# A change to a kernel

A Trainium2 kernel in raw Bass for eight cores. Each change is traced through the code before it is run; then its result is given, and at the end why.

## The inputs

From the reference program:

~~~python
kernel_name = 'mk_macaron_d2_jaxref_r8_d034b1'
~~~

The reference program's inputs, by name, type and shape, before any split over the cores:

~~~text
L0_attn_x: float32 [8, 256, 128]
L0_attn_Wqkv: float32 [384, 128]
L0_attn_Wproj: float32 [128, 128]
L0_attn_bproj: float32 [128]
L0_ffn_norm_g: float32 [128]
L0_ffn_norm_b: float32 [128]
L0_ffn_slot_g: float32 [128]
L0_ffn_slot_b: float32 [128]
L0_ffn_scale: float32 [1]
L0_ffn_slot_embeds: float32 [16, 64, 128]
L0_ffn_Wg: float32 [16, 128, 256]
L0_ffn_bg: float32 [16, 256]
L0_ffn_Wu: float32 [16, 128, 256]
L0_ffn_bu: float32 [16, 256]
L0_ffn_Wd: float32 [16, 256, 128]
L0_ffn_bd: float32 [16, 128]
L1_attn_Wq: float32 [128, 128]
L1_attn_Wk: float32 [128, 128]
L1_attn_Wv: float32 [128, 128]
L1_attn_Wo: float32 [128, 128]
L1_attn_bo: float32 [128]
L1_attn_proj: float32 [16, 32, 8]
L1_ffn_w1_w: float32 [512, 128]
L1_ffn_w1_s: float32 [512]
L1_ffn_w2_w: float32 [512, 128]
L1_ffn_w2_s: float32 [512]
L1_ffn_h1_w: float32 [512, 512]
L1_ffn_h1_s: float32 [512]
L1_ffn_h2_w: float32 [512, 512]
L1_ffn_h2_s: float32 [512]
L1_ffn_w3_w: float32 [128, 512]
L1_ffn_w3_s: float32 [128]
~~~

## The kernel

This version passes the check below. Parts that the changes do not touch are left out, as marked.

~~~python
from contextlib import ExitStack
import concourse.bass as bass
import concourse.mybir as mybir
import numpy as np
ALU = mybir.AluOpType
ACT = mybir.ActivationFunctionType
F32 = mybir.dt.float32
F32R = mybir.dt.float32r
BF16 = mybir.dt.bfloat16
I32 = mybir.dt.int32
U16 = mybir.dt.uint16
AX_X = mybir.AxisListType.X
AX_XY = mybir.AxisListType.XY
P = 128
CORES, SEQ, D = 8, 256, 128
PER = SEQ // P
EXPERTS, SLOTS, FE = 16, 64, 256
NSLOT = EXPERTS * SLOTS
ST = NSLOT // P
BANKS_L = ST // 2
EW = 3 * FE
W_BIAS, W_DOWN, PAIR = 2 * EW, 2 * EW + 2 * FE, 2 * EW + 2 * FE + D
HEADS, HD = 16, 8
FEAT = 32
HF = HEADS * FEAT
FG = HF // P
HG = HEADS // FG
QK_BANKS = ((0, 6), (1, 3))
NORM_BANK = (3, 2, 3, 3)
PHI_BANK = ((0, 1), (4, 5))
VA = HG * HD + HG
HID = 512
HK = HID // P
W12, H1 = 2 * HID, 2 * HID + HK * HID
H2 = H1 + HK * HID
FFW = H2 + HK * D
LOW = H2 // ST
LN_EPS = 1e-5
ATT_EPS = 1e-6
QK_SCALE = HD ** -0.5
MIXTURE_TILES = 13056
SLOT_BANK = ((2, 6), (3, 7))
DISP_BANK = (4, 5, 6, 4)
SUM_BANK = (7, 5, 7, 5)
ROWS_BY = ("PPAA", "VVAA")
TOKENS = PER * D
CHECKS_LA = 2
CHECKS_M1 = (0, 1, 2, 3, 4, 5)
CHECKED = 6
LEAD = 4
WARM = {"start": 14, "tokens": 6, "rows": 4, "slots": 2, "m0": 10, "la_kv": 2, "la_sums": 3, "la": 0, "m1": 10, "f0": 4, "fa_sums": 3, "fa": 8}
STAGES = ("m0", "la", "m1", "f0", "fa", "f1")
BEFORE = dict(zip(STAGES, ("ld",) + STAGES[:-1]))
LN_TOTALS = dict(moments=2 * PER, var=PER, rstd=PER, centred=PER, z0=1, z1=1, zturned=PER)
MOE_TOTALS = dict(
    zt0=1, zt1=1, affine=1, z_full=1, logits=BANKS_L, max_s=BANKS_L, exp=ST, rz=1, disp_turned=BANKS_L,
    disp_a=BANKS_L // 2, disp_b=BANKS_L // 2, slots=BANKS_L, slots_t=BANKS_L, max_part=PER, max_turned=1, negmax_n=1, shifted=BANKS_L,
    comb=BANKS_L, gate_up=ST, biased=ST, gelu=ST, hmid=ST, hturned=ST, hmid_t=ST, down=ST, eout=ST, combined=PER, zcol=PER)
FFN_TOTALS = dict(
    zhi=PER, zlo=PER, gate=HK, up=HK, silu=HK, mixed=HK, hidden0=HK, hidden1=HK, whole1=HK, whole2=HK, last=PER,
    **{f"{part}{layer}": HK for part in ("hi", "lo") for layer in range(2)})
TOTALS = {"m1": MOE_TOTALS, "f1": FFN_TOTALS}
EARLY = {}
LATE = {}
def columns(table, parts):
    at = 0
    for name, width in parts:
        table[name] = slice(at, at + width)
        at += width
    return at
N_EARLY = columns(EARLY, (("ident", P), ("norm_g", 1), ("norm_b", 1), ("slot_g", 1), ("slot_b", 1), ("scale", 1)))
N_LATE = columns(LATE, (("wqkv", 3 * D), ("wproj", D), ("headmask", D), ("bproj", D), ("bo", D), ("fw", 4 * D),
                        ("wqk_rows", 2 * D), ("proj_bd", HF), ("featmask", VA), ("ffn_s", 4 * HK), ("w3_s", D), ("headcols", HEADS)))
def as32(ap):
    return ap.bitcast(F32)
def build(nc, ins, out):
    with ExitStack() as ctx:
        def sb(name, shape, dtype=F32, scope=ctx):
            return scope.enter_context(nc.sbuf_tensor(name, shape, dtype))
        sems = {}
        def sem(name):
            stage, _, what = name.partition("_")
            if stage in STAGES and what in LN_TOTALS:
                name = f"ln_{what}"
            elif stage in ("m0", "m1", "f0", "f1") and what != "x":
                name = f"{stage[0]}_{what}"
            if name not in sems:
                sems[name] = ctx.enter_context(nc.semaphore(name))
            return sems[name]
        def earlier(name):
            stage, _, what = name.partition("_")
            if stage in STAGES and what in LN_TOTALS:
                return sum(LN_TOTALS[what] for before in STAGES[:STAGES.index(stage)] if what != "centred" or before not in ("m0", "fa"))
            return TOTALS[stage][what] if stage in TOTALS and what != "x" else 0
        def reached(name, value):
            return sem(name), value + earlier(name)
        class Steps:
            def __init__(self, name):
                self.sem, self.n = sem(name), earlier(name)
            def step(self):
                self.n += 1
                return self.sem, 1
        first = sb("first", [P, TOKENS + N_EARLY])
        x = first[:, 0:TOKENS].rearrange("p (i d) -> p i d", i=PER)
# ... lines 105 to 120 left out
        ffw = sb("ffw", [P, FFW])
# ... lines 122 to 134 left out
        gate_up = sb("gate_up", [P, LEAD, 2 * FE], F32, moe)
# ... lines 136 to 144 left out
        gate = sb("gate", [P, 2, FE], F32, moe)
# ... lines 146 to 172 left out
        fa_o = sb("fa_o", [P, PER, D], F32, fav)
        fa_ot = sb("fa_ot", [P, SEQ], F32, fav)
        fav.close()
        beyond = ExitStack()
        sb("mixture_tiles", [P, MIXTURE_TILES], F32, beyond)
        experts = ExitStack()
        wx = sb("wx", [P, ST, PAIR], F32, experts)
        experts.close()
        ffn = ExitStack()
        fz_hi = sb("fz_hi", [P, SEQ], F32R, ffn)
        fz_lo = sb("fz_lo", [P, SEQ], F32R, ffn)
        silu_out = sb("silu_out", [P, HK, SEQ], F32, ffn)
        act_whole = sb("act_whole", [P, 3, HK, SEQ], F32, ffn)
        act_hi = sb("act_hi", [P, 2, HK, SEQ], F32R, ffn)
        act_lo = sb("act_lo", [P, 2, HK, SEQ], F32R, ffn)
        ffn.close()
        beyond.close()
        ps = ctx.enter_context(nc.psum_tensor("ps", [P, 8, 512], F32))
        block = ctx.enter_context(nc.Block())
        def half(i):
            return slice(i * P, i * P + P)
        def lt(name):
            return late[:, LATE[name]]
        def early_col(name):
            return early[:, EARLY[name]]
        slot_rows = disp[:].rearrange("p k i n -> p (k i n)")[:, 0:NSLOT].rearrange("p (t d) -> p t d", t=ST)
        SH = ST // 2
        def rows_of(h, engine):
            return [h * SH + j for j in range(SH) if ROWS_BY[h][j] == engine]
        @block.sync
        def _(sp):
            for h in range(2):
                sp.dma_start(slot_rows[:, h * SH:h * SH + SH, :].rearrange("p t d -> p (t d)"), ins["slot_embeds"][h])\
                    .then_inc(sem(f"ld_slots{h}"), 16)
            for t in range(ST):
                sp.dma_start(wx[:, t, :], ins["wx"][t]).then_inc(sem(f"ld_pair{t}"), 16)
                if t == 0:
                    sp.dma_start(norm_rows[:], ins["norm_rows"]).then_inc(sem("ld_rows"), 16)
            sp.dma_start(late[:], ins["late"]).then_inc(sem("ld_late"), 16)
            sp.dma_start(ffw[:], ins["ffw"]).then_inc(sem("ld_ffw"), 16)
            view = out.rearrange("(t p) d -> p t d", p=P)
            sp.wait_ge(sem("f1_x"), 1)
            sp.dma_start(view[:, 0, :], x[:, 0, :]).then_inc(sem("stored"), 16)
            sp.wait_ge(sem("stored"), 16 * PER)
        @block.gpsimd
        def _(pool):
            def reciprocal_deviation(st):
                pool.wait_ge(*reached(f"{st}_var", PER))
                pool.tensor_tensor(rstd[st][:], var[st][:], half_power[:, 0:PER], ALU.pow).then_inc(sem(f"{st}_rstd"), PER)
            def affine_rows(st):
                gain, bias = (norm_rows[:, k * D:k * D + D].unsqueeze(1).broadcast_to([P, PER, D]) for k in range(2))
                if st == "m0":
                    pool.wait_ge(sem("ld_rows"), 16)
                    pool.wait_ge(sem("slot_normV1"), 2)
                for i in range(PER):
                    pool.wait_ge(*reached(f"{st}_z{i}", 1))
                pool.tensor_tensor(z_gained[:], z[st][:], gain, ALU.mult).then_inc(sem(f"{st}_affine"), 1)
                pool.wait_ge(*reached(f"{st}_affine", 1))
                pool.tensor_tensor(z_full[:], z_gained[:], bias, ALU.add).then_inc(sem(f"{st}_z_full"), 1)
            def with_bias(st, k, name):
                pool.wait_ge(sem(f"{BEFORE[st]}_x"), PER)
                if k == 0:
                    pool.wait_ge(sem("ld_late"), 16)
                pool.tensor_tensor(x_bias[:, k], x[:], lt(name).unsqueeze(1).broadcast_to([P, PER, D]), ALU.add)\
                    .then_inc(sem(f"{st}_xbias"), 1)
            pool.memset(half_power[:], -0.5).then_inc(sem("pool_const"), 1)
# ... lines 239 to 242 left out
            def slot_deviation(h):
                pool.wait_ge(sem("slot_var"), h + 1)
                cut = slice(h * SH, h * SH + SH)
                pool.tensor_tensor(slot_r[:, 1, cut], slot_r[:, 0, cut], half_power[:, 0:SH], ALU.pow).then_inc(sem("slot_rstd"), 1)
            def slot_norms(h):
                pool.wait_ge(sem("slot_shift"), h + 1)
                for t in rows_of(h, "P"):
                    pool.tensor_scalar(slot_rows[:, t, :], slot_rows[:, t, :], slot_r[:, 1, t:t + 1], slot_stat[:, t, 0:1], ALU.mult, ALU.add)\
                        .then_inc(sem(f"slot_normP{h}"), 1)
# ... lines 252 to 256 left out
            pool.wait_ge(sem("ld_late"), 16)
            pool.dma_start(ffw_hi[:], ins["ffw"][:, 0:H2]).then_inc(sem("ffw_hi"), 16)
            reciprocal_deviation("la")
            for i in range(PER):
# ... lines 261 to 269 left out
        def _(pe):
            def turn(dst, src):
                return pe.transpose(dst, src, ident)
            def keep_clock(bank, n):
                for _ in range(n):
                    pe.matmul(ps[:, bank, :], zeros[:, 0:P], zeros[:], start=True, stop=True, skip_group_check=True)
            def turn_tokens(st, banks):
                for i in range(PER):
                    pe.wait_ge(*reached(f"{st}_z{i}", 1))
                    turn(ps[:, banks[i], 0:P], z[st][:, i, :])\
                        .then_inc(sem(f"{st}_zturned"), 1)
            def turn_slot_rows(h):
                for j in range(SH):
                    who = ROWS_BY[h][j]
                    pe.wait_ge(sem(f"slot_norm{who}{h}"), ROWS_BY[h][:j + 1].count(who))
                    mm = turn(ps[:, SLOT_BANK[h][j // 2], half(j % 2)], slot_rows[:, h * SH + j, :])
                    if j % 2:
                        mm.then_inc(sem("slot_turned"), 1)
            def moe_tensor(st):
# ... lines 289 to 303 left out
                for k in range(BANKS_L):
                    if st == "m0":
                        if k == 2:
                            keep_clock(7, WARM["slots"])
                            turn_slot_rows(1)
                        pe.wait_ge(sem("slot_tV" if k % 2 else "slot_tA"), k // 2 + 1)
                    if st == "m1" and k == 3:
                        pe.wait_ge(sem("qk_feat"), 2)
# ... lines 312 to 316 left out
                def dispatch_ready(k):
                    pe.wait_ge(*reached(f"{st}_disp_b" if k < 2 else f"{st}_disp_a", k % 2 + 1))
                def turn_dispatch(k):
                    pe.wait_ge(*reached(f"{st}_exp", 2 * k + 2))
                    if k == 3:
                        dispatch_ready(0)
                    for i in range(PER):
                        for h in range(2):
                            mm = turn(ps[:, DISP_BANK[k], i * SEQ + h * P:i * SEQ + h * P + P], disp_t[:, 2 * k + h, half(i)])
                    mm.then_inc(sem(f"{st}_disp_turned"), 1)
                def slots(k):
                    dispatch_ready(k)
                    if k == 0:
                        pe.wait_ge(*reached(f"{st}_z_full", 1))
                    if k >= 2:
                        pe.wait_ge(*reached(f"{st}_slots_t", k - 1))
                    for i in range(PER):
                        mm = pe.matmul(ps[:, SUM_BANK[k], 0:2 * P], z_full[:, i, :], disp[:, k, i, :], start=i == 0, stop=i == PER - 1)
                    mm.then_inc(sem(f"{st}_slots"), 1)
# ... lines 336 to 357 left out
                def gate_and_up(t):
                    pe.wait_ge(*reached(f"{st}_slots_t", BANKS_L if t == 1 else t // 2 + 1))
                    if t >= 2:
                        pe.wait_ge(*reached(f"{st}_biased", t - 1))
                    if st == "m0":
                        pe.wait_ge(sem(f"ld_pair{t}"), 16)
                    for e in range(2):
                        mm = pe.matmul(ps[e * SLOTS:e * SLOTS + SLOTS, 4 + t % 2, :], slots_t[:, t * P + e * SLOTS:t * P + e * SLOTS + SLOTS],
                                       wx[:, t, e * EW:e * EW + 2 * FE], start=True, stop=True)
                    mm.then_inc(sem(f"{st}_gate_up"), 1)
                def turn_hidden(t):
                    pe.wait_ge(*reached(f"{st}_hmid", t + 1))
                    if t < 2:
                        pe.wait_ge(*reached(f"{st}_comb", t + 1))
                    else:
                        pe.wait_ge(*reached(f"{st}_hmid_t", t - 1))
                    for f in range(2):
                        mm = turn(ps[:, t % 2, half(f)], hmid[:, t % 2, half(f)])
                    mm.then_inc(sem(f"{st}_hturned"), 1)
# ... lines 377 to 418 left out
            def linear_attention_tensor(st):
# ... lines 420 to 422 left out
                for i in range(PER):
                    pe.wait_ge(sem(f"{st}_zt"), i + 1)
                    pe.matmul(ps[:, 2 + i, 0:D], la_zt[:, half(i)], wqkv[:, D:2 * D], start=True, stop=True).then_inc(sem(f"{st}_keys"), 1)
                pe.matmul(ps[:, 1, 0:SEQ], wqkv[:, 0:D], la_zt[:], start=True, stop=True).then_inc(sem(f"{st}_queries"), 1)
                for i in range(PER):
                    mm = pe.matmul(ps[:, 7, half(i)], la_zt[:, half(i)], wqkv[:, 2 * D:3 * D], start=True, stop=True)
                mm.then_inc(sem(f"{st}_values"), 1)
                pe.wait_ge(sem("den_rows"), 3)
                for i in range(PER):
                    pe.matmul(ps[:, 4 + i, 0:D + HEADS], den_rows[:, 0:P], den_rows[:, P:], start=True, stop=False, skip_group_check=True)
                pe.wait_ge(sem(f"{st}_v"), 1)
                pe.wait_ge(sem("la_ones"), 1)
# ... lines 435 to 439 left out
                pe.wait_ge(sem(f"{st}_qfeat"), 1)
                pe.wait_ge(sem(f"{st}_kv"), 2)
                for i in range(PER):
                    pe.matmul(ps[:, 4 + i, 0:D + HEADS], la_feat[:, 1, half(i)], la_kv[:], start=False, stop=True, skip_group_check=True)\
                        .then_inc(sem(f"{st}_sums"), 1)
                keep_clock(0, WARM["la_sums"])
                for i in range(PER):
                    pe.wait_ge(sem(f"{st}_o"), i + 1)
                    turn(ps[:, 2 + i, 0:P], la_o[:, i, :]).then_inc(sem(f"{st}_oturned"), 1)
                for i in range(PER):
                    pe.wait_ge(sem(f"{st}_ot"), i + 1)
                    pe.matmul(ps[:, 7 * i, 0:D], la_ot[:, half(i)], lt("wproj"), start=True, stop=True).then_inc(sem(f"{st}_projected"), 1)
                for k, bank in QK_BANKS:
                    pe.matmul(ps[:, bank, :], lt("wqk_rows")[:, k * D:k * D + D], lt("proj_bd"), start=True, stop=True).then_inc(sem("qk_feat_ps"), 1)
                keep_clock(1, WARM[st])
            def ffn_tensor(st):
                def network(exact):
                    w = ffw_hi if exact else ffw
                    view = (lambda ap: ap) if exact else as32
                    turn_tokens(st, (6, 7))
                    pe.wait_ge(*reached(f"{st}_zhi", PER))
                    for o in range(HK):
                        for bank, block in ((o, o), (4 + o, HK + o)):
                            pe.matmul(ps[:, bank, 0:SEQ], w[:, half(block)], view(fz_hi[:]), start=True, stop=False, skip_group_check=True)
                        pe.wait_ge(*reached(f"{st}_zlo", PER))
                        for bank, block, name in ((o, o, "gate"), (4 + o, HK + o, "up")):
                            pe.matmul(ps[:, bank, 0:SEQ], w[:, half(block)], view(fz_lo[:]), start=False, stop=True, skip_group_check=True)\
                                .then_inc(sem(f"{st}_{name}"), 1)
                    for layer in range(2):
                        def product(k, part, o):
                            at = (W12, H1)[layer] + k * HID + o * P
                            return pe.matmul(ps[:, 4 * layer + o, 0:SEQ], w[:, at:at + P], view(part[:, layer, k, :]),
                                             start=k == 0 and part is act_hi, stop=k == HK - 1 and part is act_lo, skip_group_check=True)
                        first = ((0, "hi"), (0, "lo"), (1, "hi")) if layer == 0 else ((0, "hi"), (1, "hi"), (0, "lo"))
                        for k, name in first + ((1, "lo"), (2, "hi"), (2, "lo")):
                            pe.wait_ge(*reached(f"{st}_{name}{layer}", k + 1))
                            for o in range(HK):
                                if (k, name) == (0, "hi"):
                                    pe.wait_ge(*reached(f"{st}_silu" if layer == 0 else f"{st}_mixed", o + 1))
                                product(k, act_hi if name == "hi" else act_lo, o)
                        pe.wait_ge(*reached(f"{st}_hi{layer}", HK))
                        pe.wait_ge(*reached(f"{st}_lo{layer}", HK))
                        for o in range(HK):
                            product(HK - 1, act_hi, o)
                            product(HK - 1, act_lo, o).then_inc(sem(f"{st}_hidden{layer}"), 1)
                if st == "f0":
                    pe.wait_ge(sem("inexact"), 1)
                    pe.wait_ge(sem("ffw_hi"), 16)
                any_low = pe.value_load(inexact[:], min_val=0, max_val=1)
                with pe.If(any_low != 0):
                    network(False)
                with pe.If(any_low == 0):
                    network(True)
                if st == "f0":
                    pe.wait_ge(sem("w3_scaled"), 1)
                for k in range(HK):
                    pe.wait_ge(*reached(f"{st}_whole2", k + 1))
                    for i in range(PER):
                        mm = pe.matmul(ps[:, i, 0:D], act_whole[:, 2, k, half(i)], ffw[:, H2 + k * D:H2 + k * D + D], start=k == 0, stop=k == HK - 1)
                        if k == HK - 1:
                            mm.then_inc(sem(f"{st}_last"), 1)
                if st != "f1":
                    keep_clock(2, WARM[st])
            def favor_tensor(st):
                fw = lt("fw")
                def transposed(k, tokens, bank):
                    pe.matmul(ps[:, bank, tokens], fw[:, k * D:k * D + D], fa_zt[:, tokens], start=True, stop=True).then_inc(sem(f"{st}_qk"), 1)
                def features(a):
                    pe.matmul(ps[:, 4 + a, :], fa_zt[:, half(a % 2)], qk_feat[:, a // 2, :], start=True, stop=True).then_inc(sem(f"{st}_xw"), 1)
                def norms(k, tiles):
                    for i in tiles:
                        for r in range(2):
                            at = i * P + r * 64
                            mm = pe.matmul(ps[r * 64:r * 64 + 64, NORM_BANK[2 * k + i], i * HEADS:i * HEADS + HEADS], fa_sq[:, k, at:at + 64],
                                           lt("headcols"), start=True, stop=True)
                    mm.then_inc(sem(f"{st}_norms"), 1)
                turn_tokens(st, (6, 7))
                pe.wait_ge(sem(f"{st}_zt"), 1)
                transposed(0, half(0), 0)
                features(0)
# ... lines 520 to 526 left out
                for i in range(PER):
                    mm = pe.matmul(ps[:, 1, half(i)], fa_zt[:, half(i)], fw[:, 2 * D:3 * D], start=True, stop=True)
                mm.then_inc(sem(f"{st}_vrows"), 1)
                norms(0, (1,))
# ... lines 531 to 539 left out
                for i in range(PER):
                    pe.matmul(ps[:, 2, 0:FG * VA], fa_eps[:], va[:, i, :], start=i == 0, stop=False, skip_group_check=True)
                for i in range(PER):
                    pe.wait_ge(sem(f"{st}_exp"), i + 1)
                    for g in range(FG):
                        for r in range(2):
                            at = g * P + r * 64
                            mm = pe.matmul(ps[r * 64:r * 64 + 64, 2, g * VA:g * VA + VA], fa_phi[:, i, at:at + 64],
                                           fa_v[:, i, g, :], start=False, stop=i == PER - 1, skip_group_check=True)
# ... lines 549 to 556 left out
                for i in range(PER):
                    for side in range(2):
                        pe.wait_ge(sem(f"{st}_phit{side}"), i + 1)
                    for g in range(FG):
                        for r in range(2):
# ... lines 562 to 568 left out
                for i in range(PER):
                    pe.wait_ge(sem(f"{st}_ot"), i + 1)
                    pe.matmul(ps[:, 4 + i, 0:D], fa_ot[:, half(i)], fw[:, 3 * D:4 * D], start=True, stop=True).then_inc(sem(f"{st}_projected"), 1)
                keep_clock(3, WARM[st])
            for st in STAGES:
                {"m": moe_tensor, "l": linear_attention_tensor, "f": ffn_tensor}[st[0]](st) if st != "fa" else favor_tensor(st)
        @block.scalar
        def _(act):
            def second_scaled(st):
                act.wait_ge(*reached(f"{st}_centred", PER))
                act.wait_ge(*reached(f"{st}_rstd", PER))
                act.mul(z[st][:, 1, :], z[st][:, 1, :], rstd[st][:, 1:2]).then_inc(sem(f"{st}_z1"), 1)
            ffw_low = ffw[:, 0:H2].bitcast(U16).rearrange("p (c h) -> p c h", h=2)[:, :, 0]
            def low_halves(u):
                if u > 0:
                    act.wait_ge(sem("inexact_sum"), u)
                act.activation(differs[:], ffw_low[:, u * LOW:u * LOW + LOW], ACT.Copy, accum_out=inexact_sum[:, u:u + 1])\
                    .then_inc(sem("inexact_sum"), 1)
            def moe_scalar(st):
                def exponentials(k):
                    act.wait_ge(*reached(f"{st}_max_s", k + 1))
                    for h in range(2):
                        t = 2 * k + h
                        act.activation(disp_t[:, t, :], ps[:, k, h * SEQ:h * SEQ + SEQ], ACT.Exp, bias=negmax_s[:, t:t + 1],
                                       accum_out=zsum_s[:, t:t + 1]).then_inc(sem(f"{st}_exp"), 1)
                def dispatch(k):
                    act.wait_ge(*reached(f"{st}_disp_turned", k + 1))
                    act.copy(disp[:, k].rearrange("p i n -> p (i n)"), ps[:, DISP_BANK[k], :]).then_inc(sem(f"{st}_disp_a"), 1)
                def slots_out(k):
                    act.wait_ge(*reached(f"{st}_slots", k + 1))
                    act.copy(slots_t[:, 2 * k * P:2 * k * P + 2 * P], ps[:, SUM_BANK[k], 0:2 * P]).then_inc(sem(f"{st}_slots_t"), 1)
                def combine_weights(k):
                    act.wait_ge(*reached(f"{st}_shifted", k + 1))
                    act.activation(comb[:, 2 * k:2 * k + 2, :].rearrange("p t n -> p (t n)"), ps[:, k, :], ACT.Exp).then_inc(sem(f"{st}_comb"), 1)
# ... lines 603 to 607 left out
                def slot_norms(h):
                    act.wait_ge(sem("slot_shift"), h + 1)
                    for t in rows_of(h, "A"):
                        act.activation(slot_rows[:, t, :], slot_rows[:, t, :], ACT.Identity, bias=slot_stat[:, t, 0:1], scale=slot_r[:, 1, t:t + 1])\
                            .then_inc(sem(f"slot_normA{h}"), 1)
                def slots_turned_out(h):
                    act.wait_ge(sem("slot_turned"), 2 * h + 1)
                    act.activation(slot_t[:, h * 512:h * 512 + 2 * P], ps[:, SLOT_BANK[h][0], 0:2 * P], ACT.Identity,
                                   bias=slot_col[:, 1:2], scale=slot_col[:, 0:1]).then_inc(sem("slot_tA"), 1)
                def tokens_out(i):
                    act.wait_ge(*reached(f"{st}_zturned", i + 1))
                    act.activation(zt[:, half(i)], ps[:, 4 + i, 0:P], ACT.Identity, bias=early_col("norm_b"), scale=early_col("norm_g"))\
                        .then_inc(sem(f"{st}_zt{i}"), 1)
# ... lines 621 to 641 left out
                def gelu(t):
                    act.wait_ge(*reached(f"{st}_biased", t + 1))
                    if t >= 2:
                        act.wait_ge(*reached(f"{st}_hmid", t - 1))
                    act.activation(gate[:, t % 2, :], gate_up[:, t % LEAD, 0:FE], ACT.Gelu).then_inc(sem(f"{st}_gelu"), 1)
                gelu(0)
                for t in range(ST):
# ... lines 649 to 653 left out
                    act.copy(hmid_t[:, t % 2, :], ps[:, t % 2, 0:FE]).then_inc(sem(f"{st}_hmid_t"), 1)
                    if st == "m1" and t in CHECKS_M1:
                        low_halves(CHECKS_LA + CHECKS_M1.index(t))
                if st == "m1":
                    act.preload_act_table(ACT.Silu)
                else:
                    act.preload_act_table(ACT.Exp)
            def linear_attention_scalar(st):
# ... lines 662 to 667 left out
                    act.activation(la_exp[:, 0, half(i)], ps[:, 2 + i, 0:D], ACT.Exp).then_inc(sem(f"{st}_kexp"), 1)
                act.wait_ge(sem(f"{st}_queries"), 1)
                act.activation(la_exp[:, 1, :], ps[:, 1, 0:SEQ], ACT.Exp).then_inc(sem(f"{st}_qexp"), 1)
                act.wait_ge(sem(f"{st}_values"), 1)
                act.copy(la_v[:, :, 0:D], ps[:, 7, 0:SEQ].rearrange("p (i c) -> p i c", i=PER)).then_inc(sem(f"{st}_v"), 1)
                for i in range(PER):
                    act.wait_ge(sem(f"{st}_oturned"), i + 1)
                    act.copy(la_ot[:, half(i)], ps[:, 2 + i, 0:P]).then_inc(sem(f"{st}_ot"), 1)
                act.wait_ge(sem("ld_ffw"), 16)
                for u in range(CHECKS_LA):
                    low_halves(u)
                for k, bank in QK_BANKS:
                    act.wait_ge(sem("qk_feat_ps"), k + 1)
                    act.mul(qk_feat[:, k, :], ps[:, bank, :], QK_SCALE).then_inc(sem("qk_feat"), 1)
            def ffn_scalar(st):
                second_scaled(st)
                for i in range(PER):
                    act.wait_ge(*reached(f"{st}_zturned", i + 1))
                    act.copy(fz_hi[:, half(i)], ps[:, 6 + i, 0:P]).then_inc(sem(f"{st}_zhi"), 1)
                scales = lt("ffn_s")
                def silu(o):
                    act.wait_ge(*reached(f"{st}_gate", o + 1))
                    act.activation(silu_out[:, o, :], ps[:, o, 0:SEQ], ACT.Silu, scale=scales[:, o:o + 1]).then_inc(sem(f"{st}_silu"), 1)
                def rounded(o):
                    act.wait_ge(*reached(f"{st}_mixed", o + 1))
                    act.copy(act_hi[:, 0, o, :], act_whole[:, 0, o, :]).then_inc(sem(f"{st}_hi0"), 1)
                for o in range(HK - 1):
                    silu(o)
                rounded(0)
                silu(HK - 1)
                for o in range(1, HK):
                    rounded(o)
                act.preload_act_table(ACT.Gelu)
                for layer in range(2):
                    for o in range(HK):
                        act.wait_ge(*reached(f"{st}_hidden{layer}", o + 1))
                        scale = scales[:, (2 + layer) * HK + o:(2 + layer) * HK + o + 1]
                        if layer == 0:
                            act.activation(act_hi[:, 1, o, :], ps[:, o, 0:SEQ], ACT.Gelu, scale=scale).then_inc(sem(f"{st}_hi1"), 1)
                        act.activation(act_whole[:, layer + 1, o, :], ps[:, 4 * layer + o, 0:SEQ], ACT.Gelu, scale=scale)\
                            .then_inc(sem(f"{st}_whole{layer + 1}"), 1)
                if st == "f0":
                    act.preload_act_table(ACT.Exp)
            def favor_scalar(st):
                for i in range(PER):
                    act.wait_ge(*reached(f"{st}_zturned", i + 1))
                    act.copy(fa_zt[:, half(i)], ps[:, 6 + i, 0:P]).then_inc(sem(f"{st}_zt"), 1)
                for n, (k, tokens, bank) in enumerate(((0, half(0), 0), (0, half(1), 1), (1, slice(0, SEQ), 0))):
                    act.wait_ge(sem(f"{st}_qk"), n + 1)
                    act.activation(fa_sq[:, k, tokens], ps[:, bank, tokens], ACT.Square, scale=QK_SCALE * 0.5 ** 0.5).then_inc(sem(f"{st}_sq"), 1)
                def exponentials(tiles):
                    for a in tiles:
                        act.wait_ge(sem(f"{st}_sub"), a + 1)
                        act.activation(fa_phi[:, a, :], fa_phi[:, a, :], ACT.Exp, scale=rstd[st][:, a % PER:a % PER + 1]).then_inc(sem(f"{st}_exp"), 1)
                for i in range(PER):
                    act.wait_ge(*reached(f"{st}_rstd", i + 1))
                exponentials((0,))
                act.wait_ge(sem(f"{st}_vrows"), 1)
                for i in range(PER):
                    act.mul(fa_v[:, i, :, 0:HG * HD], ps[:, 1, half(i)].rearrange("p (g d) -> p g d", g=FG), rstd[st][:, i:i + 1])\
                        .then_inc(sem(f"{st}_v"), 1)
                exponentials((1,))
                exponentials(range(PER, 2 * PER))
                for i in range(PER):
                    act.wait_ge(sem(f"{st}_phi_turned"), 2 * i + 1)
                    act.activation(fa_phit[:, i, 0:FG // 2].rearrange("p g n -> p (g n)"), ps[:, PHI_BANK[i][0], 0:2 * P], ACT.Identity, bias=fa_eps[:, 0:1])\
                        .then_inc(sem(f"{st}_phit0"), 1)
                act.preload_act_table(ACT.Silu)
                for i in range(PER):
                    act.wait_ge(sem(f"{st}_oturned"), i + 1)
                    act.copy(fa_ot[:, half(i)], ps[:, i, 0:P]).then_inc(sem(f"{st}_ot"), 1)
            for st in STAGES:
                {"m": moe_scalar, "l": linear_attention_scalar, "f": ffn_scalar}[st[0]](st) if st != "fa" else favor_scalar(st)
            act.wait_ge(sem("f1_x"), PER)
            act.dma_start(out.rearrange("(t p) d -> p t d", p=P)[:, 1, :], x[:, 1, :]).then_inc(sem("stored"), 16)
        @block.vector
        def _(dve):
            def normalise(st):
                go = Steps(f"{st}_moments")
                for i in range(PER):
                    dve.wait_ge(sem(f"{BEFORE[st]}_x"), i + 1)
                    dve.bn_stats(bn[st][:, i, :], x[:, i, :]).then_inc(*go.step())
                for i in range(PER):
                    dve.wait_ge(go.sem, go.n - PER + 1)
                    dve.bn_aggr(mom[st][:, i, :], bn[st][:, i, :]).then_inc(*go.step())
                dve.wait_ge(go.sem, go.n)
                a, b = (1.0 + LN_EPS, LN_EPS * LN_EPS) if st[0] == "m" else (1.0, LN_EPS)
                dve.tensor_scalar(var[st][:], mom[st][:, :, 1], a, b, ALU.mult, ALU.add).then_inc(sem(f"{st}_var"), PER)
                for i in range(PER):
                    dve.tensor_scalar(z[st][:, i, :], x[:, i, :], mom[st][:, i, 0:1], None, ALU.subtract).then_inc(sem(f"{st}_centred"), 1)
            def first_scaled(st):
                dve.wait_ge(*reached(f"{st}_centred", 1))
                dve.wait_ge(*reached(f"{st}_rstd", PER))
                dve.tensor_scalar(z[st][:, 0, :], z[st][:, 0, :], rstd[st][:, 0:1], None, ALU.mult).then_inc(sem(f"{st}_z0"), 1)
            def features_centred(st):
                go = Steps(f"{st}_moments")
                for i in range(PER):
                    dve.wait_ge(sem(f"{BEFORE[st]}_x"), i + 1)
                    dve.bn_stats(bn[st][:, i, :], x[:, i, :]).then_inc(*go.step())
                    dve.wait_ge(go.sem, go.n)
                    dve.bn_aggr(mom[st][:, i, :], bn[st][:, i, :]).then_inc(*go.step())
                    dve.wait_ge(go.sem, go.n)
                    dve.tensor_scalar(z[st][:, i, :], x[:, i, :], mom[st][:, i, 0:1], None, ALU.subtract).then_inc(sem(f"{st}_z{i}"), 1)
                dve.tensor_scalar(var[st][:], mom[st][:, :, 1], LN_EPS, None, ALU.add).then_inc(sem(f"{st}_var"), PER)
            def first_moments():
                go = Steps("m0_moments")
                dve.wait_ge(sem("ld_first"), 16)
                for i in range(PER):
                    dve.bn_stats(bn["m0"][:, i, :], x[:, i, :]).then_inc(*go.step())
                for i in range(PER):
                    dve.wait_ge(go.sem, i + 1)
                    dve.bn_aggr(mom["m0"][:, i, :], bn["m0"][:, i, :]).then_inc(*go.step())
                dve.wait_ge(go.sem, go.n)
                dve.tensor_scalar(var["m0"][:], mom["m0"][:, :, 1], 1.0 + LN_EPS, LN_EPS * LN_EPS, ALU.mult, ALU.add).then_inc(sem("m0_var"), PER)
            def slot_statistics(h):
                dve.wait_ge(sem(f"ld_slots{h}"), 16)
                for t in range(h * SH, h * SH + SH):
                    dve.bn_stats(slot_stat[:, t, 2:8], slot_rows[:, t, :]).then_inc(sem(f"slot_steps{h}"), 1)
            def slot_moments(h):
                for t in range(h * SH, h * SH + SH):
                    dve.wait_ge(sem(f"slot_steps{h}"), t - h * SH + 1)
                    dve.bn_aggr(slot_stat[:, t, 0:2], slot_stat[:, t, 2:8]).then_inc(sem(f"slot_steps{h}"), 1)
                dve.wait_ge(sem(f"slot_steps{h}"), 2 * SH)
                cut = slice(h * SH, h * SH + SH)
                dve.tensor_scalar(slot_r[:, 0, cut], slot_stat[:, cut, 1], LN_EPS, None, ALU.add).then_inc(sem("slot_var"), 1)
            def slots_turned_out(h):
                dve.wait_ge(sem("slot_turned"), 2 * h + 2)
                dve.wait_ge(sem("slot_col"), 2)
                dve.tensor_scalar(slot_t[:, h * 512 + 2 * P:h * 512 + 512], ps[:, SLOT_BANK[h][1], 0:2 * P], slot_col[:, 0:1], slot_col[:, 1:2],
                                  ALU.mult, ALU.add).then_inc(sem("slot_tV"), 1)
            def token_out(st, i):
                dve.wait_ge(*reached(f"{st}_zturned", i + 1))
                dve.tensor_scalar(zt[:, half(i)], ps[:, 4 + i, 0:P], early_col("norm_g"), early_col("norm_b"), ALU.mult, ALU.add)\
                    .then_inc(sem(f"{st}_zt{i}"), 1)
            def logit_maximum(st, k):
                dve.wait_ge(*reached(f"{st}_logits", k + 1))
                dve.tensor_reduce(negmax_s[:, 2 * k:2 * k + 2], ps[:, k, :].rearrange("p (t n) -> p t n", t=2), AX_X, ALU.max, negate=True)\
                    .then_inc(sem(f"{st}_max_s"), 1)
            def slot_norms(h):
                dve.wait_ge(sem("slot_shift"), h + 1)
                for t in rows_of(h, "V"):
                    dve.tensor_scalar(slot_rows[:, t, :], slot_rows[:, t, :], slot_r[:, 1, t:t + 1], slot_stat[:, t, 0:1], ALU.mult, ALU.add)\
                        .then_inc(sem(f"slot_normV{h}"), 1)
            def slot_shift(h):
                dve.wait_ge(sem("slot_rstd"), h + 1)
                cut = slice(h * SH, h * SH + SH)
                dve.scalar_tensor_tensor(slot_stat[:, cut, 0], slot_stat[:, cut, 0], -1.0, slot_r[:, 1, cut], ALU.mult, ALU.mult)\
                    .then_inc(sem("slot_shift"), 1)
            def slot_columns():
                dve.wait_ge(sem("ld_first"), 16)
                for k, name in enumerate(("slot_g", "slot_b")):
                    dve.tensor_tensor(slot_col[:, k:k + 1], early_col(name), early_col("scale"), ALU.mult).then_inc(sem("slot_col"), 1)
            def moe_vector(st):
                if st == "m0":
# ... lines 822 to 859 left out
                def biased(t):
                    if t == 0:
                        dve.wait_ge(*reached(f"{st}_rz", 1))
                    dve.wait_ge(*reached(f"{st}_gate_up", t + 1))
                    if t >= LEAD:
                        dve.wait_ge(*reached(f"{st}_hmid", t - LEAD + 1))
                    dve.scalar_tensor_tensor(gate_up[:, t % LEAD, :], ps[:, 4 + t % 2, :], rz_s[:, t:t + 1], wx[:, t, W_BIAS:W_DOWN], ALU.mult, ALU.add)\
                        .then_inc(sem(f"{st}_biased"), 1)
                def mix(t):
                    dve.wait_ge(*reached(f"{st}_gelu", t + 1))
                    if t >= 2:
                        dve.wait_ge(*reached(f"{st}_hturned", t - 1))
                    dve.tensor_tensor(hmid[:, t % 2, :], gate_up[:, t % LEAD, FE:2 * FE], gate[:, t % 2, :], ALU.mult).then_inc(sem(f"{st}_hmid"), 1)
                def experts_out(t):
                    dve.wait_ge(*reached(f"{st}_down", t + 1))
                    dve.tensor_tensor(eout[:, t, 0:D], ps[:, 2 + t % 2, 0:D], wx[:, t, W_DOWN:PAIR], ALU.add).then_inc(sem(f"{st}_eout"), 1)
                for t in range(LEAD - 2):
                    biased(t)
# ... lines 878 to 899 left out
                for i in range(PER):
                    dve.wait_ge(*reached(f"{st}_zcol", i + 1))
                    dve.scalar_tensor_tensor(x[:, i, :], ps[:, 6 + i, 0:D], zcol[:, i:i + 1], x[:, i, :], ALU.mult, ALU.add).then_inc(sem(f"{st}_x"), 1)
            def linear_attention_vector(st):
                def key_features(i):
                    dve.wait_ge(sem(f"{st}_kexp"), i + 1)
                    dve.tensor_scalar(la_min[:, 0, half(i)], la_exp[:, 0, half(i)], 1.0, None, ALU.min).then_inc(sem(f"{st}_kmin"), 1)
                    dve.wait_ge(sem(f"{st}_kmin"), i + 1)
                    dve.scalar_tensor_tensor(la_feat[:, 0, half(i)], ps[:, 2 + i, 0:D], 0.0, la_min[:, 0, half(i)], ALU.max, ALU.add)\
                        .then_inc(sem(f"{st}_kfeat"), 1)
                normalise(st)
# ... lines 911 to 916 left out
                dve.wait_ge(sem(f"{st}_qmin"), 1)
                dve.scalar_tensor_tensor(la_feat[:, 1, :], ps[:, 1, 0:SEQ], 0.0, la_min[:, 1, :], ALU.max, ALU.add).then_inc(sem(f"{st}_qfeat"), 1)
                dve.wait_ge(sem("ld_late"), 16)
                dve.wait_ge(sem(f"{st}_kv_sums"), 1)
# ... lines 921 to 925 left out
                for i in range(PER):
                    dve.wait_ge(sem(f"{st}_divide"), i + 1)
                    dve.tensor_tensor(la_o[:, i, :].rearrange("p (h d) -> p h d", d=HD), ps[:, 4 + i, 0:D].rearrange("p (h d) -> p h d", d=HD),
                                      la_den[:, i, :].unsqueeze(2).broadcast_to([P, HEADS, HD]), ALU.mult).then_inc(sem(f"{st}_o"), 1)
                dve.wait_ge(sem(f"{st}_xbias"), 1)
                for i in range(PER):
                    dve.wait_ge(sem(f"{st}_projected"), i + 1)
                    dve.tensor_tensor(x[:, i, :], ps[:, 7 * i, 0:D], x_bias[:, 0, i, :], ALU.add).then_inc(sem(f"{st}_x"), 1)
            def ffn_vector(st):
                def low(layer, o, ready):
                    dve.wait_ge(*reached(f"{st}_hi{layer}", o + 1))
                    dve.wait_ge(*reached(f"{st}_{ready}", o + 1))
                    dve.tensor_tensor(act_lo[:, layer, o, :], act_whole[:, layer, o, :], as32(act_hi[:, layer, o, :]), ALU.subtract)\
                        .then_inc(sem(f"{st}_lo{layer}"), 1)
                normalise(st)
                first_scaled(st)
                for i in range(PER):
                    dve.wait_ge(*reached(f"{st}_zhi", i + 1))
                    dve.tensor_tensor(fz_lo[:, half(i)], ps[:, 6 + i, 0:P], as32(fz_hi[:, half(i)]), ALU.subtract).then_inc(sem(f"{st}_zlo"), 1)
                scales = lt("ffn_s")
                for o in range(HK):
                    dve.wait_ge(*reached(f"{st}_up", o + 1))
                    dve.wait_ge(*reached(f"{st}_silu", o + 1))
                    dve.scalar_tensor_tensor(act_whole[:, 0, o, :], ps[:, 4 + o, 0:SEQ], scales[:, HK + o:HK + o + 1], silu_out[:, o, :],
                                             ALU.mult, ALU.mult).then_inc(sem(f"{st}_mixed"), 1)
                    if o >= 1:
                        low(0, o - 1, "mixed")
                low(0, HK - 1, "mixed")
                if st == "f0":
                    w3 = ffw[:, H2:].rearrange("p (k d) -> p k d", k=HK)
                    dve.tensor_scalar(w3_half[:], lt("w3_s"), 0.5, None, ALU.mult).then_inc(sem("w3_half"), 1)
                    dve.wait_ge(sem("w3_half"), 1)
                    dve.wait_ge(sem("ld_ffw"), 16)
                    dve.tensor_tensor(w3, w3, w3_half[:].unsqueeze(1).broadcast_to([P, HK, D]), ALU.mult).then_inc(sem("w3_scaled"), 1)
                for o in range(HK):
                    low(1, o, "whole1")
                for i in range(PER):
                    dve.wait_ge(*reached(f"{st}_last", i + 1))
                    dve.tensor_tensor(x[:, i, :], ps[:, i, 0:D], x[:, i, :], ALU.add).then_inc(sem(f"{st}_x"), 1)
            def favor_vector(st):
                def by_head(ap):
                    return ap.rearrange("p (h m) -> p h m", m=FEAT)
                def maximum(a):
                    dve.wait_ge(sem(f"{st}_xw"), a + 1)
                    dve.tensor_reduce(fa_max[:, a, :], by_head(ps[:, 4 + a, :]), AX_X, ALU.max).then_inc(sem(f"{st}_max"), 1)
                def shift(a):
                    i = a % PER
                    dve.wait_ge(sem(f"{st}_max"), a + 1)
                    dve.wait_ge(sem(f"{st}_norms"), min(a + 1, 3))
                    dve.wait_ge(*reached(f"{st}_rstd", i + 1))
                    dve.scalar_tensor_tensor(fa_shift[:, a, :], ps[:, NORM_BANK[a], i * HEADS:i * HEADS + HEADS], rstd[st][:, i:i + 1],
                                             fa_max[:, a, :], ALU.mult, ALU.add).then_inc(sem(f"{st}_shift"), 1)
                def subtract(a):
                    dve.wait_ge(sem(f"{st}_shift"), a + 1)
                    dve.tensor_tensor(by_head(fa_phi[:, a, :]), by_head(ps[:, 4 + a, :]),
                                      fa_shift[:, a, :].unsqueeze(2).broadcast_to([P, HEADS, FEAT]), ALU.subtract).then_inc(sem(f"{st}_sub"), 1)
                features_centred(st)
                dve.memset(fa_v[:, :, :, HG * HD:], 1.0).then_inc(sem("fa_const"), 1)
                dve.memset(fa_eps[:], ATT_EPS).then_inc(sem("fa_const"), 1)
                for tiles in ((0,), (1,), (2, 3)):
                    for step in (maximum, shift, subtract):
                        for a in tiles:
                            step(a)
                dve.wait_ge(sem(f"{st}_kv_sums"), 1)
                dve.tensor_tensor(fa_kv[:], ps[:, 2, 0:FG * VA].rearrange("p (g v) -> p g v", g=FG), lt("featmask").unsqueeze(1).broadcast_to([P, FG, VA]),
                                  ALU.mult).then_inc(sem(f"{st}_kv"), 1)
                go = Steps(f"{st}_divide")
                sums = [ps[:, 6 + i, 0:FG * VA].rearrange("p (g v) -> p g v", g=FG) for i in range(PER)]
                den = [fa_den[:, i, :].rearrange("p (g h) -> p g h", g=FG) for i in range(PER)]
                for i in range(PER):
                    dve.wait_ge(sem(f"{st}_phi_turned"), 2 * i + 2)
                    dve.tensor_scalar(fa_phit[:, i, FG // 2:].rearrange("p g n -> p (g n)"), ps[:, PHI_BANK[i][1], 0:2 * P], ATT_EPS, None, ALU.add)\
                        .then_inc(sem(f"{st}_phit1"), 1)
                for i in range(PER):
                    dve.wait_ge(sem(f"{st}_sums"), i + 1)
                    dve.tensor_scalar(den[i], sums[i][:, :, HG * HD:], ATT_EPS * FEAT, None, ALU.add).then_inc(*go.step())
                    dve.wait_ge(go.sem, go.n)
                    dve.reciprocal(fa_den[:, i, :], fa_den[:, i, :]).then_inc(*go.step())
                    dve.wait_ge(go.sem, go.n)
                    dve.tensor_tensor(fa_o[:, i, :].rearrange("p (g h d) -> p g h d", g=FG, h=HG),
                                      sums[i][:, :, 0:HG * HD].rearrange("p g (h d) -> p g h d", h=HG),
                                      den[i].unsqueeze(3).broadcast_to([P, FG, HG, HD]), ALU.mult).then_inc(sem(f"{st}_o"), 1)
                dve.wait_ge(sem(f"{st}_xbias"), 1)
                for i in range(PER):
                    dve.wait_ge(sem(f"{st}_projected"), i + 1)
                    dve.tensor_tensor(x[:, i, :], ps[:, 4 + i, 0:D], x_bias[:, 1, i, :], ALU.add).then_inc(sem(f"{st}_x"), 1)
            for st in STAGES:
                {"m": moe_vector, "l": linear_attention_vector, "f": ffn_vector}[st[0]](st) if st != "fa" else favor_vector(st)
# ... lines 1014 to 1048 left out
def kernel(**inputs):
# ... lines 1050 to 1057 left out
    ins = {k[3:]: nc.dram_tensor(k, v.shape, F32, kind="ExternalInput").ap() for k, v in maps[0].items()}
    out = nc.dram_tensor("out_0", (SEQ, D), F32, kind="ExternalOutput").ap()
# ... lines 1060 to 1063 left out
~~~

## The check

Each version is built for the chip and then run in the instruction-level simulator with its race detector on. The run must end, and the outputs must be finite and agree with the reference within bounds. A version can fail by a data race, a semaphore race, a deadlock, NaN or inf, wrong values, a read of memory that it has not written, or a refusal by the build. The simulator fills memory that was never written with NaN and refuses most reads of bytes that still belong to an earlier tile.

## Change 1, to the kernel above

~~~diff
--- before.py
+++ after.py
@@ -57,7 +57,7 @@
     disp_a=BANKS_L // 2, disp_b=BANKS_L // 2, slots=BANKS_L, slots_t=BANKS_L, max_part=PER, max_turned=1, negmax_n=1, shifted=BANKS_L,
     comb=BANKS_L, gate_up=ST, biased=ST, gelu=ST, hmid=ST, hturned=ST, hmid_t=ST, down=ST, eout=ST, combined=PER, zcol=PER)
 FFN_TOTALS = dict(
-    zhi=PER, zlo=PER, gate=HK, up=HK, silu=HK, mixed=HK, hidden0=HK, hidden1=HK, whole1=HK, whole2=HK, last=PER,
+    zhi=PER, zlo=PER, gate_up=HK, silu=HK, mixed=HK, hidden0=HK, hidden1=HK, whole1=HK, whole2=HK, last=PER,
     **{f"{part}{layer}": HK for part in ("hi", "lo") for layer in range(2)})
 TOTALS = {"m1": MOE_TOTALS, "f1": FFN_TOTALS}
 EARLY = {}
@@ -191,6 +191,10 @@
         block = ctx.enter_context(nc.Block())
         def half(i):
             return slice(i * P, i * P + P)
+        def gate_or_up(side, o):
+            return ps[:, o, SEQ * side:SEQ * side + SEQ]
+        def hidden(layer, o):
+            return ps[:, 4 * (1 - layer) + o, 0:SEQ]
         def lt(name):
             return late[:, LATE[name]]
         def early_col(name):
@@ -458,24 +462,26 @@
                     view = (lambda ap: ap) if exact else as32
                     turn_tokens(st, (6, 7))
                     pe.wait_ge(*reached(f"{st}_zhi", PER))
-                    for o in range(HK):
-                        for bank, block in ((o, o), (4 + o, HK + o)):
-                            pe.matmul(ps[:, bank, 0:SEQ], w[:, half(block)], view(fz_hi[:]), start=True, stop=False, skip_group_check=True)
+                    for pair in range(HK // 2):
+                        for o in (2 * pair, 2 * pair + 1):
+                            for side in range(2):
+                                pe.matmul(gate_or_up(side, o), w[:, half(side * HK + o)], view(fz_hi[:]), start=True, stop=False, skip_group_check=True)
                         pe.wait_ge(*reached(f"{st}_zlo", PER))
-                        for bank, block, name in ((o, o, "gate"), (4 + o, HK + o, "up")):
-                            pe.matmul(ps[:, bank, 0:SEQ], w[:, half(block)], view(fz_lo[:]), start=False, stop=True, skip_group_check=True)\
-                                .then_inc(sem(f"{st}_{name}"), 1)
+                        for o in (2 * pair, 2 * pair + 1):
+                            for side in range(2):
+                                mm = pe.matmul(gate_or_up(side, o), w[:, half(side * HK + o)], view(fz_lo[:]), start=False, stop=True, skip_group_check=True)
+                            mm.then_inc(sem(f"{st}_gate_up"), 1)
                     for layer in range(2):
                         def product(k, part, o):
                             at = (W12, H1)[layer] + k * HID + o * P
-                            return pe.matmul(ps[:, 4 * layer + o, 0:SEQ], w[:, at:at + P], view(part[:, layer, k, :]),
+                            return pe.matmul(hidden(layer, o), w[:, at:at + P], view(part[:, layer, k, :]),
                                              start=k == 0 and part is act_hi, stop=k == HK - 1 and part is act_lo, skip_group_check=True)
                         first = ((0, "hi"), (0, "lo"), (1, "hi")) if layer == 0 else ((0, "hi"), (1, "hi"), (0, "lo"))
                         for k, name in first + ((1, "lo"), (2, "hi"), (2, "lo")):
                             pe.wait_ge(*reached(f"{st}_{name}{layer}", k + 1))
                             for o in range(HK):
-                                if (k, name) == (0, "hi"):
-                                    pe.wait_ge(*reached(f"{st}_silu" if layer == 0 else f"{st}_mixed", o + 1))
+                                if (k, name) == (0, "hi") and layer == 1:
+                                    pe.wait_ge(*reached(f"{st}_mixed", o + 1))
                                 product(k, act_hi if name == "hi" else act_lo, o)
                         pe.wait_ge(*reached(f"{st}_hi{layer}", HK))
                         pe.wait_ge(*reached(f"{st}_lo{layer}", HK))
@@ -495,7 +501,7 @@
                 for k in range(HK):
                     pe.wait_ge(*reached(f"{st}_whole2", k + 1))
                     for i in range(PER):
-                        mm = pe.matmul(ps[:, i, 0:D], act_whole[:, 2, k, half(i)], ffw[:, H2 + k * D:H2 + k * D + D], start=k == 0, stop=k == HK - 1)
+                        mm = pe.matmul(ps[:, 4 + i, 0:D], act_whole[:, 2, k, half(i)], ffw[:, H2 + k * D:H2 + k * D + D], start=k == 0, stop=k == HK - 1)
                         if k == HK - 1:
                             mm.then_inc(sem(f"{st}_last"), 1)
                 if st != "f1":
@@ -686,25 +692,24 @@
                     act.copy(fz_hi[:, half(i)], ps[:, 6 + i, 0:P]).then_inc(sem(f"{st}_zhi"), 1)
                 scales = lt("ffn_s")
                 def silu(o):
-                    act.wait_ge(*reached(f"{st}_gate", o + 1))
-                    act.activation(silu_out[:, o, :], ps[:, o, 0:SEQ], ACT.Silu, scale=scales[:, o:o + 1]).then_inc(sem(f"{st}_silu"), 1)
+                    act.wait_ge(*reached(f"{st}_gate_up", o + 1))
+                    act.activation(silu_out[:, o, :], gate_or_up(0, o), ACT.Silu, scale=scales[:, o:o + 1]).then_inc(sem(f"{st}_silu"), 1)
                 def rounded(o):
                     act.wait_ge(*reached(f"{st}_mixed", o + 1))
                     act.copy(act_hi[:, 0, o, :], act_whole[:, 0, o, :]).then_inc(sem(f"{st}_hi0"), 1)
-                for o in range(HK - 1):
+                silu(0)
+                for o in range(1, HK):
                     silu(o)
-                rounded(0)
-                silu(HK - 1)
-                for o in range(1, HK):
-                    rounded(o)
+                    rounded(o - 1)
+                rounded(HK - 1)
                 act.preload_act_table(ACT.Gelu)
                 for layer in range(2):
                     for o in range(HK):
                         act.wait_ge(*reached(f"{st}_hidden{layer}", o + 1))
                         scale = scales[:, (2 + layer) * HK + o:(2 + layer) * HK + o + 1]
                         if layer == 0:
-                            act.activation(act_hi[:, 1, o, :], ps[:, o, 0:SEQ], ACT.Gelu, scale=scale).then_inc(sem(f"{st}_hi1"), 1)
-                        act.activation(act_whole[:, layer + 1, o, :], ps[:, 4 * layer + o, 0:SEQ], ACT.Gelu, scale=scale)\
+                            act.activation(act_hi[:, 1, o, :], hidden(0, o), ACT.Gelu, scale=scale).then_inc(sem(f"{st}_hi1"), 1)
+                        act.activation(act_whole[:, layer + 1, o, :], hidden(layer, o), ACT.Gelu, scale=scale)\
                             .then_inc(sem(f"{st}_whole{layer + 1}"), 1)
                 if st == "f0":
                     act.preload_act_table(ACT.Exp)
@@ -944,9 +949,8 @@
                     dve.tensor_tensor(fz_lo[:, half(i)], ps[:, 6 + i, 0:P], as32(fz_hi[:, half(i)]), ALU.subtract).then_inc(sem(f"{st}_zlo"), 1)
                 scales = lt("ffn_s")
                 for o in range(HK):
-                    dve.wait_ge(*reached(f"{st}_up", o + 1))
                     dve.wait_ge(*reached(f"{st}_silu", o + 1))
-                    dve.scalar_tensor_tensor(act_whole[:, 0, o, :], ps[:, 4 + o, 0:SEQ], scales[:, HK + o:HK + o + 1], silu_out[:, o, :],
+                    dve.scalar_tensor_tensor(act_whole[:, 0, o, :], gate_or_up(1, o), scales[:, HK + o:HK + o + 1], silu_out[:, o, :],
                                              ALU.mult, ALU.mult).then_inc(sem(f"{st}_mixed"), 1)
                     if o >= 1:
                         low(0, o - 1, "mixed")
@@ -961,7 +965,7 @@
                     low(1, o, "whole1")
                 for i in range(PER):
                     dve.wait_ge(*reached(f"{st}_last", i + 1))
-                    dve.tensor_tensor(x[:, i, :], ps[:, i, 0:D], x[:, i, :], ALU.add).then_inc(sem(f"{st}_x"), 1)
+                    dve.tensor_tensor(x[:, i, :], ps[:, 4 + i, 0:D], x[:, i, :], ALU.add).then_inc(sem(f"{st}_x"), 1)
             def favor_vector(st):
                 def by_head(ap):
                     return ap.rearrange("p (h m) -> p h m", m=FEAT)
~~~

### Trace

1. The hunks, in diff order.
 - `FFN_TOTALS` drops `gate` and `up` and adds `gate_up=HK`.
 - New helpers: `gate_or_up(side, o)` is bank o, columns 0:256 or 256:512. `hidden(layer, o)` is bank 4+o for layer 0 and bank o for layer 1.
 - PE gate/up loop: banks 0..3 only, in pairs of o, with one increment of `gate_up` per o.
 - PE `product`: banks swapped, and the layer 0 wait on `silu` removed.
 - PE last product: banks 4 and 5.
 - ACT: `silu` waits `gate_up`, `rounded` is interleaved, and the Gelu reads use `hidden`.
 - DVE: the wait on `up` is removed, the up operand moves to bank o, and the residual add reads 4+i.

2. Semaphore names and counts. `sem("f0_gate_up")` becomes `f_gate_up`, while the mixture's becomes `m_gate_up`, so the two do not collide. HK = 512/128 = 4. The new loop increments at o = 0,1,2,3, which is four times per stage. `earlier("f1_gate_up")` is `TOTALS["f1"]["gate_up"]` = 4, so f1 waits for 5..8. The increment sits on the side 1 low product, the last of the two for that o. Matmuls complete in program order, so the count covers both halves.

3. Does the ACT/DVE interleaving close a cycle? ACT runs silu(0), silu(1), rounded(0), silu(2), rounded(1), silu(3), rounded(2), rounded(3).
 - DVE trip o=0 needs silu 1 and yields mixed 1.
 - DVE trip o=1 needs silu 2, yields mixed 2, then `low(0, 0)` needs hi0 1. That comes from rounded(0), which needs only mixed 1.
 - DVE trip o=3 needs silu 4, which ACT issues after rounded(1), which needs mixed 2. After it, low(0,2) needs hi0 3 from rounded(2), which needs mixed 3.
 No cycle appears.

4. The removed waits. DVE lost `up`, o + 1. It still waits `silu` o+1, and silu(o) waited for `gate_up` o+1, which already covers the up half. The same wait puts DVE's read of bank o after ACT's read of bank o, so ACT and DVE do not meet in that bank. PE's removed layer 0 wait on `silu` guarded banks 0..3, which layer 0 no longer writes.

5. Do layer 0's new banks 4..7 meet a live reader? Banks 6 and 7 hold the turned tokens, read by ACT for `zhi` and by DVE for `zlo`. PE waits `zhi` PER and `zlo` PER before any layer 0 product. Banks 4 and 5 were last read by DVE in the residual add of fa before f1. The turned tokens depend on `normalise`, which waits both `x` increments. The last such use before f0 lies partly in left-out lines, but m1's x increments come after it on the printed path.

6. Layer 1 writes banks 0..3. `if (k, name) == (0, "hi") and layer == 1` waits mixed o+1, so DVE has read the up half of bank o, and by step 4 ACT has read the gate half. The order holds for o=0, 1 and 3 alike.

7. The last product goes to banks 4 and 5, where layer 0 results sat. PE waits `whole2` k+1, which ACT produces after all its layer 0 reads on its FIFO queue. DVE reads bank 4 after `last` 1, while PE may still write bank 5, a different bank. `keep_clock(2, ...)` after f0 writes bank 2, whose layer 1 result was read before whole2 reached 4. In fa, `features(0)` writes bank 4 only after both token turns, hence after both f0 x increments.

8. Now the accumulation inside one bank. For o=0 the PE queue holds, in the first inner loop:
 - `pe.matmul(gate_or_up(side, o), ..., view(fz_hi[:]), start=True, stop=False, skip_group_check=True)` with side 0: bank 0, columns 0:256.
 - The same line with side 1: bank 0, columns 256:512, again `start=True`.
 Each output has 128 partitions, so all four quadrants are written. Do the two groups stay independent because their columns are disjoint? The Trainium skill's PSUM page says that `first_mm` clears the written bits, not the data, over the whole 2 KiB bank on the quadrants written, and that a second such matmul makes the first group's next unflagged matmul overwrite its partial sum.

9. Written bits by hand for bank 0. After side 0 high: bits set on 0:256, data W_gate·z_hi. After side 1 high: all bits of the bank are cleared, then set on 256:512; columns 0:256 keep their data with clear bits. Then o=1 does the same in bank 1 and does not touch bank 0. After the `zlo` wait, side 0 low runs with `start=False`: bits on 0:256 are clear, so it overwrites with W_gate·z_lo alone. Side 1 low finds its bits set and adds correctly. Bank 1 fares the same; for pair 1, banks 2 and 3 likewise. No line between the high and low products restores the gate half.

10. Does any check stop it earlier? `skip_group_check=True` turns off the group check on these matmuls, and no access is unordered or unwritten here. Both `network(True)` and `network(False)` run this code, so the branch does not matter.

11. Effect on values. `fz_lo` is the rounding remainder of z after `fz_hi`, a small fraction of z. `silu` therefore sees a gate near zero in every row and column, its output is near zero, and its product with up is tiny. The feed-forward branch, in f0 and again in f1, shrinks towards nothing. All numbers stay finite: Silu of a small value is finite, and x keeps its residual.

12. Weighing. Waits, counts, bank reuse and engine order close. The one fault is the second `start=True` in the same bank, which destroys the gate's high part on every schedule, for all four o, in both feed-forward stages. The forecast is a run that ends with finite but wrong output.

Verdict before the run: it gives wrong values (chance of passing: 9 in 100).

### Result

The version passed the check.

## Why change 1 passed

A near version failed with a data race:

~~~text
PsumBankConflict: PSUM bank conflict (core 0): PE WRITE(ps) and the earlier Activation READ(ps) both use PSUM bank 2, partitions 0-31, and nothing orders them: the earlier instruction is Activation instruction #105 and engine PE is only synchronized with Activation instructions through #104.
Prior Instruction I-1465 : ACT Activation wait:S[f_gate]>=3 out=[dt.float32@silu_out_set+512:[[1024, 128], [1, 256]]] in=[dt.float32@ps_set+1024:[[4096, 128], [1, 256]], 0, dt.float32@late_set+2214:[[2372, 128], [1, 1]], 0] func=ActivationFunctionType.Silu  update:S[f_silu]++1
[cut]
~~~

From that version to this one (the hunks that bear on the fault; 4 others are left out):

~~~diff
--- before.py
+++ after.py
@@ -192,6 +192,8 @@
         def half(i):
             return slice(i * P, i * P + P)
+        def gate_or_up(side, o):
+            return ps[:, o, SEQ * side:SEQ * side + SEQ]
         def hidden(layer, o):
-            return ps[:, 4 * layer + o, SEQ * (1 - layer):SEQ * (2 - layer)]
+            return ps[:, 4 * (1 - layer) + o, 0:SEQ]
         def lt(name):
             return late[:, LATE[name]]
@@ -463,11 +465,11 @@
                     for pair in range(HK // 2):
                         for o in (2 * pair, 2 * pair + 1):
-                            for bank, block in ((o, o), (4 + o, HK + o)):
-                                pe.matmul(ps[:, bank, 0:SEQ], w[:, half(block)], view(fz_hi[:]), start=True, stop=False, skip_group_check=True)
+                            for side in range(2):
+                                pe.matmul(gate_or_up(side, o), w[:, half(side * HK + o)], view(fz_hi[:]), start=True, stop=False, skip_group_check=True)
                         pe.wait_ge(*reached(f"{st}_zlo", PER))
                         for o in (2 * pair, 2 * pair + 1):
-                            for bank, block, name in ((o, o, "gate"), (4 + o, HK + o, "up")):
-                                pe.matmul(ps[:, bank, 0:SEQ], w[:, half(block)], view(fz_lo[:]), start=False, stop=True, skip_group_check=True)\
-                                    .then_inc(sem(f"{st}_{name}"), 1)
+                            for side in range(2):
+                                mm = pe.matmul(gate_or_up(side, o), w[:, half(side * HK + o)], view(fz_lo[:]), start=False, stop=True, skip_group_check=True)
+                            mm.then_inc(sem(f"{st}_gate_up"), 1)
                     for layer in range(2):
                         def product(k, part, o):
@@ -948,7 +950,6 @@
                 scales = lt("ffn_s")
                 for o in range(HK):
-                    dve.wait_ge(*reached(f"{st}_up", o + 1))
                     dve.wait_ge(*reached(f"{st}_silu", o + 1))
-                    dve.scalar_tensor_tensor(act_whole[:, 0, o, :], ps[:, 4 + o, 0:SEQ], scales[:, HK + o:HK + o + 1], silu_out[:, o, :],
+                    dve.scalar_tensor_tensor(act_whole[:, 0, o, :], gate_or_up(1, o), scales[:, HK + o:HK + o + 1], silu_out[:, o, :],
                                              ALU.mult, ALU.mult).then_inc(sem(f"{st}_mixed"), 1)
                     if o >= 1:
~~~

The easiest break was layer 0 of the network, whose wait on `silu` the change removes. What keeps it right is `return ps[:, 4 * (1 - layer) + o, 0:SEQ]`: layer 0 goes to banks 4 to 7, while ACT still reads gates in banks 0 to 3. `gate_or_up` moves the up half, and DVE's read of it, out of banks 4 to 7. The turned tokens in 6 and 7 are covered by `zhi` and `zlo`. Layer 1 returns to bank o only after `mixed` o + 1.

The near version's `hidden` put layer 0 in bank o, columns 256:512. I-1465 waits `f_gate` >= 3 and reads `ps_set+1024`, so it is `silu(2)` in bank 2. PE had waited only for `hi0` 1, and `rounded(0)` stands just before `silu(2)` on ACT, so `rounded(0)` is likely #104. Different columns do not help: the message names the bank, and the Trainium skill's PSUM page says ACT and PE collide per bank and quadrant.

The check shows passing values with two `start=True` groups in one bank. If `start=True` is `first_mm`, that page predicts the gate's high part lost on trn2. If that loss exceeds the check's bounds, page and result pull apart; no run on the chip is shown.

The trace in hindsight. Steps 9, 11 and 12 carried the wrong forecast. Step 9 took `view(fz_hi[:]), start=True, stop=False, skip_group_check=True` on side 1 to clear side 0's bits in the simulator, as the PSUM page measures on silicon. That the simulator clears a whole bank, and not just the columns written, was assumed.

Step 11 then called the loss large without comparing the feed-forward branch with the check's bounds, which are not printed. The pass shows that at least one of these assumptions failed, but not which. The printed code could not have settled the simulator's clearing rule; nor is a bound printed against which to weigh the size in step 11, so step 12 was too strong in its forecast of wrong output. As a reading of the page, step 9 stands.

Steps 4 to 7 close the ordering risks correctly. Step 4 names the fact that the near version lacked: layer 0 no longer writes banks 0 to 3.

To carry over. When a change drops a wait on a PSUM reader, check that the next writer's whole bank, not only its columns, is free of that reader. When two `start=True` groups share a bank, keep what the skill page predicts for trn2 apart from what the simulator will report.
